# A change to a kernel

A Trainium2 kernel in raw Bass for eight cores. Each change is traced through the code before it is run; then its result is given, and at the end why.

## The inputs

From the reference program:

~~~python
kernel_name = 'mk_recurrent_d1_jaxref_2048_9d3a5e'
def setup_inputs(seed: int = 0):
    np.random.seed(seed)
    _w = jnp.asarray
    def _L0_attn_setup():
        import jax, jax.numpy as jnp
        import numpy as np
        D_HEAD = 64
        WINDOW = 64
        ROPE_BASE = 10000.0
        def _rope(x):
            L, d = (x.shape[-2], x.shape[-1])
            half = d // 2
            inv_freq = 1.0 / ROPE_BASE ** (jnp.arange(half, dtype=jnp.float32) / half)
            ang = jnp.arange(L, dtype=jnp.float32)[:, None] * inv_freq
            cos, sin = (jnp.cos(ang), jnp.sin(ang))
            x1, x2 = (x[..., :half], x[..., half:])
            return jnp.concatenate([x1 * cos - x2 * sin, x1 * sin + x2 * cos], axis=-1)
        key = jax.random.key(seed)
        ks = jax.random.split(key, 4)
        B, L, D, H = (4, 2048, 2048, 2048)
        nh = H // D_HEAD
        S = 16
        u = jax.random.normal(ks[0], (B, L, D), jnp.float32)
        Wqkv = jax.random.normal(ks[1], (3 * H, D), jnp.float32) / np.sqrt(D)
        bqkv = jnp.zeros((3 * H,), jnp.float32)
        Wo = jax.random.normal(ks[2], (D, H), jnp.float32) / np.sqrt(H)
        bo = jnp.zeros((D,), jnp.float32)
        sinks = jax.random.normal(ks[3], (nh, S, D_HEAD), jnp.float32) / np.sqrt(D_HEAD)
        return {'u': u, 'Wqkv': Wqkv, 'bqkv': bqkv, 'Wo': Wo, 'bo': bo, 'sinks': sinks}
    _L0_attn_in = _L0_attn_setup()
    def _L0_ffn_setup():
        import jax, jax.numpy as jnp
        import numpy as np
        HIDDEN = 2048
        INTER = 8192
        BATCH, LOCAL_SEQ = (2, 4096)
        key = jax.random.key(seed)
        k1, k2, k3 = jax.random.split(key, 3)
        h_shard = jax.random.normal(k1, (BATCH, LOCAL_SEQ, HIDDEN), dtype=jnp.float32)
        w_gate_up = jax.random.normal(k2, (2 * INTER, HIDDEN), dtype=jnp.float32) * 0.02
        w_down = jax.random.normal(k3, (HIDDEN, INTER), dtype=jnp.float32) * 0.02
        return {'h_shard': h_shard, 'w_gate_up': w_gate_up, 'w_down': w_down}
    _L0_ffn_in = _L0_ffn_setup()
    _d = {
        "L0_attn_u": _L0_attn_in["u"],
        "L0_attn_Wqkv": _L0_attn_in["Wqkv"],
        "L0_attn_bqkv": _L0_attn_in["bqkv"],
        "L0_attn_Wo": _L0_attn_in["Wo"],
        "L0_attn_bo": _L0_attn_in["bo"],
        "L0_attn_sinks": _L0_attn_in["sinks"],
        "L0_ffn_w_gate_up": _L0_ffn_in["w_gate_up"],
        "L0_ffn_w_down": _L0_ffn_in["w_down"],
    }
    _x0 = _d["L0_attn_u"]
    _d["L0_attn_u"] = jax.random.normal(jax.random.fold_in(jax.random.key(seed), 1), (2, 4096, 2048), dtype=_x0.dtype)
    del _x0
    return _d
~~~

## The kernel

This version passes the check below. Parts that the changes do not touch are left out, as marked.

~~~python
import numpy as np
from contextlib import ExitStack
import concourse.bass as bass
import concourse.mybir as mybir
from concourse.bass_utils import run_bass_kernel_spmd
F32 = mybir.dt.float32
BF16 = mybir.dt.bfloat16
AF = mybir.ActivationFunctionType
OP = mybir.AluOpType
B, L, D = 2, 4096, 2048
NCORE = 8
TOK = 1024
HALO = 64
EXT = TOK + 2 * HALO
NT = EXT // 128
DH = 64
NH = 32
NS = 16
NEG = 1.0e30
NQUAD = 8
WIN = 208
LAG = 6
NU = 128
NRING = 6
NGRP = 64
NBLK = 8
LAST_TICK = NU + LAG
M1, M3, M4, M7, M5, M2, M6 = range(7)
W_FFN = NQUAD * 6
W_OUT = W_FFN + NBLK * 24
W_ALL = W_OUT + 16
def w_group(i):
    return W_FFN + 24 * (i // 8) + 2 * (i % 8)
def w_down(b, op):
    return W_FFN + 24 * b + 16 + op
def build_program2():
    nc = bass.Bass("TRN2", target_bir_lowering=False)
    d_u = nc.dram_tensor("u_ext", [EXT, D], F32, kind="ExternalInput").ap()
    d_xt = nc.dram_tensor("x_feat", [D, TOK], F32, kind="ExternalInput").ap()
    d_wqkv = nc.dram_tensor("wqkv_pack", [48, 128, 2048], F32, kind="ExternalInput").ap()
    d_wo = nc.dram_tensor("wo_pack", [16, 128, 2048], F32, kind="ExternalInput").ap()
    d_wgu = nc.dram_tensor("wgu_pack", [128, 128, 2048], F32, kind="ExternalInput").ap()
    d_wd = nc.dram_tensor("wd_pack", [64, 128, 2048], F32, kind="ExternalInput").ap()
    d_bias = nc.dram_tensor("bias_pc", [128, 64], F32, kind="ExternalInput").ap()
    d_sinkt = nc.dram_tensor("sinks_t", [128, 16 * NS], F32, kind="ExternalInput").ap()
    d_sinkn = nc.dram_tensor("sinks_n", [NS, 2048], F32, kind="ExternalInput").ap()
    d_ck = nc.dram_tensor("ck", [128, EXT], F32, kind="ExternalInput").ap()
    d_sk = nc.dram_tensor("sk", [128, EXT], F32, kind="ExternalInput").ap()
    d_masks = nc.dram_tensor("masks", [128, 4 * 128], F32, kind="ExternalInput").ap()
    d_ident = nc.dram_tensor("ident", [128, 128], F32, kind="ExternalInput").ap()
    d_consts = nc.dram_tensor("consts", [128, 4], F32, kind="ExternalInput").ap()
    d_out = nc.dram_tensor("out", [D, TOK], F32, kind="ExternalOutput").ap()
    d_oscr = nc.dram_tensor("o_scr", [16, 128, TOK], BF16, kind="Internal").ap()
    with ExitStack() as glob:
        eg = glob.enter_context
        def sem(name):
            return eg(nc.semaphore(name))
        base = 16512
        def at(name, off, shape, dt):
            return nc.alloc_sbuf_tensor_at(name, shape, dt, offset=base + off)
        O_XN, O_RING, O_CONST, O_S, O_T = 0, 36864, 61440, 69632, 94208
        O_SNAP, O_G, O_H, O_GSB, O_X = 104448, 110592, 118784, 135168, 200704
        xn = at("xn", O_XN, [128, 16, EXT], BF16)
        ring = [at(f"ring{i}", O_RING + 4096 * i, [128, 2048], BF16) for i in range(NRING)]
        c0 = O_CONST
        bias = at("bias", c0, [128, 64], F32)
        ident = at("id_bf", c0 + 256, [128, 128], BF16)
# ... lines 68 to 88 left out
        st_k = [at("st_k0", O_G + 4096, [128, EXT], BF16), at("st_k1", O_X + 9088, [128, EXT], BF16)]
        ck_t = at("ck_t", O_H, [128, EXT], F32)
        sk_t = at("sk_t", O_H + 4608, [128, EXT], F32)
        st_v = [at(f"st_v{i}", O_H + 9216 + 2304 * i, [128, EXT], BF16) for i in range(2)]
        cq_t = at("cq_t", O_S + 16384, [128, TOK], F32)
        sq_t = at("sq_t", O_S + 20480, [128, TOK], F32)
        o_att = O_GSB
        q_bd = [at(f"q_bd{i}", o_att + 26176 * i, [128, 2, 16, 128], BF16) for i in range(2)]
        k_f = [at(f"k_f{i}", o_att + 8192 + 26176 * i, [128, 2, NT, 144], BF16) for i in range(2)]
        v_t = [at(f"v_t{i}", o_att + 13376 + 26176 * i, [128, NT, 256], BF16) for i in range(2)]
# ... lines 99 to 109 left out
        bank = [eg(nc.psum_tensor(f"bank{i}", [128, 512], F32)) for i in range(6)]
        sT = ExitStack()
        tbank = [sT.enter_context(nc.psum_tensor(f"tbank{i}", [128, 8, 128], BF16)) for i in range(2)]
        sT.close()
        bank += [eg(nc.psum_tensor(f"bank{i + 6}", [128, 512], F32)) for i in range(2)]
# ... lines 115 to 124 left out
        s_xt = sem("xn_turned")
# ... lines 126 to 128 left out
        s_w = [sem(f"w_loaded{i}") for i in range(NRING)]
        s_mm = sem("proj_done")
        s_rope = sem("rotated")
        s_comb = sem("rope_summed")
        s_vev = sem("v_evicted")
        s_ks = sem("sinks_copied")
        s_qst = [sem(f"q_staged{i}") for i in range(2)]
        s_kst = [sem(f"k_staged{i}") for i in range(2)]
        s_vt = [sem(f"v_turned{i}") for i in range(2)]
        s_e = [sem(f"e_copied{i}") for i in range(2)]
        s_sc = sem("scores_done")
        s_mk = sem("scores_masked")
# ... lines 141 to 145 left out
        s_pv = sem("pv_done")
# ... lines 147 to 164 left out
        s_add = sem("residual_added")
        s_out = [sem(f"out_stored{i}") for i in range(3)]
        QA, QB, KA, KB, V0, V1 = range(6)
        order0 = [(KA, 0), (KB, 0), (QA, 0), (QB, 0), (KA, 1), (KB, 1), (V0, 0), (V0, 1), (V1, 0),
                  (V1, 1), (QA, 1), (QB, 1), (KA, 2), (KB, 2), (V0, 2), (V1, 2)]
        order1 = [(QA, 0), (QB, 0), (QA, 1), (QB, 1), (KA, 0), (KB, 0), (KA, 1), (KB, 1), (KA, 2),
                  (KB, 2), (V0, 0), (V0, 1), (V0, 2), (V1, 0), (V1, 1), (V1, 2)]
        unit = [(g,) + x for g in range(NQUAD) for x in (order1 if g else order0)]
        is_v = [1 if x[1] >= V0 else 0 for x in unit]
        v_upto = [sum(is_v[:n + 1]) for n in range(len(unit))]
        qk_upto = [n + 1 - v_upto[n] for n in range(len(unit))]
        end_of = {}
        for n, (g, w, part) in enumerate(unit):
            end_of[g, w] = n
        NV = 6
        def span(w, part):
            return (HALO + 512 * part, 512) if w in (QA, QB) else (384 * part, 384)
        beside = [[] for _ in range(16 * NQUAD)]
        step = 0
        for n in range(16, 16 * NQUAD):
            if n < 20:
                continue
            g, k = n // 16, n % 16
            beside[n].append(step)
            step += 1
            if 2 <= g <= 5 and k == 8:
                beside[n].append(step)
                step += 1
        assert step == NU - 16
        def ticks_at(q):
            k = NU - 16 + q // 2
            return [k] if q % 2 == 0 and k < LAST_TICK else []
        def early(i):
            return i < 6
# ... lines 199 to 206 left out
        def act_n(j, x):
            return 4 * j + {"12": 1, "11": 2, "21": 3, "22": 4}[x]
        def pool_h(j):
            return 2 * (j + 1) + 2 * min(j + 1, 3)
        def pool_g(j, x):
            return pool_h(j - 1) + (1 if x == "11" else 2)
        def load_u(s, i):
            if i >= 4:
                s.wait_ge(s_xn, i - 3)
            s.dma_start(out=u_buf[i % 4][:], in_=d_u[i * 128:(i + 1) * 128, :]).then_inc(s_u[i % 4], 16)
        def stage_q(s, g, j):
            if j == 0:
                s.wait_ge(s_comb, 5 * g + (4 if g == 0 else 2))
                if g >= 2:
                    s.wait_ge(s_sc, 16 * (g - 1))
                if g <= 1:
                    s.wait_ge(s_zst, 3)
            for half in range(2):
                h, lo = j // 2, (j // 2) * 64 + half * 32
                s.dma_start(out=q_bd[g % 2][lo:lo + 32, j % 2, :, 64 * h:64 * h + 64],
                            in_=st_q[half][32 * j:32 * j + 32, :].rearrange("p (n q) -> p n q", n=16)
                            ).then_inc(s_qst[g % 2], 16)
        def stage_k(s, g, j):
            if j == 0:
                s.wait_ge(s_comb, 5 * g + 5)
                if g >= 2:
                    s.wait_ge(s_sc, 16 * (g - 1))
            for half in range(2):
                lo = (j // 2) * 64 + half * 32
                s.dma_start(out=k_f[g % 2][lo:lo + 32, j % 2, :, 0:128],
                            in_=st_k[half][32 * j:32 * j + 32, :].rearrange("p (t c) -> p t c", t=NT)
                            ).then_inc(s_kst[g % 2], 16)
        def turn_v(s, g, pp):
            s.wait_ge(s_vev, NV * g + ((5 + pp) if g == 0 else 3 * (pp + 1)))
            if g >= 2:
                s.wait_ge(s_pv, 16 * (g - 1))
            s.dma_start_transpose(out=v_t[g % 2][:, :, pp * 128:(pp + 1) * 128],
                                  in_=st_v[pp][:]).then_inc(s_vt[pp], 16)
        def copy_sinks(s, g):
            if g >= 2:
                s.wait_ge(s_pv, 16 * (g - 1))
            if g <= 1:
                s.wait_ge(s_zero, 1)
                s.wait_ge(s_msk, 48)
            s.dma_start(out=e_lo[g % 2][0:NS, :, :],
                        in_=sinkn[:, g * 256:(g + 1) * 256].unsqueeze(1).to_broadcast([NS, 8, 256])
                        ).then_inc(s_e[g % 2], 16)
            s.dma_start(out=e_hi[g % 2][112:128, :, :],
                        in_=sinkn[:, g * 256:(g + 1) * 256].unsqueeze(1).to_broadcast([NS, 8, 256])
                        ).then_inc(s_e[g % 2], 16)
        def copy_e(s, g):
            s.wait_ge(s_vt[0], 16 * (g + 1))
            s.wait_ge(s_vt[1], 16 * (g + 1))
            s.dma_start(out=e_lo[g % 2][16:80, :, :], in_=v_t[g % 2][0:64, 1:9, :]).then_inc(s_e[g % 2], 16)
            s.dma_start(out=e_hi[g % 2][48:112, :, :], in_=v_t[g % 2][64:128, 0:8, :]).then_inc(s_e[g % 2], 16)
        def turn_p(s, u):
            s.wait_ge(s_nm, u + 1)
            if u >= 6:
                s.wait_ge(s_pv, u - 5)
            s.dma_start_transpose(out=p_t[u % 6][:], in_=p_bf[u % 6][:]).then_inc(s_pt[u % 6], 16)
        def store_o(s, c):
            s.wait_ge(s_oev, 8 * (c + 1))
            s.dma_start(out=d_oscr[c], in_=o_buf[c % 2][:]).then_inc(s_ost[c % 2], 16)
        def tick_sync(s, k):
            if 0 <= k - 1 < NU:
                turn_p(s, k - 1)
            if k >= LAG + 9 and (k - LAG - 9) % 8 == 0:
                store_o(s, (k - LAG - 9) // 8)
        def run_sync(s):
            s.dma_start(out=consts[:], in_=d_consts).then_inc(s_cst, 16)
            load_u(s, 0)
            load_u(s, 1)
            s.dma_start(out=bias[:], in_=d_bias).then_inc(s_cst, 16)
            load_u(s, 2)
            s.wait_ge(s_u[2], 16)
            load_u(s, 3)
            s.dma_start(out=ck_t[:], in_=d_ck).then_inc(s_tab, 16)
            s.dma_start(out=sk_t[:], in_=d_sk).then_inc(s_tab, 16)
            for i in range(4, NT):
                load_u(s, i)
            for j in range(4):
                stage_q(s, 0, j)
            for j in range(4):
                stage_k(s, 0, j)
            copy_sinks(s, 0)
            turn_v(s, 0, 0)
            turn_v(s, 0, 1)
            copy_e(s, 0)
            for n in range(16, 16 * NQUAD):
                g, k = n // 16, n % 16
                for x in beside[n]:
                    tick_sync(s, x)
                if k in (5, 6, 7, 8):
                    stage_q(s, g, k - 5)
                if k in (11, 12, 13, 14):
                    stage_k(s, g, k - 11)
                if k == 9:
                    copy_sinks(s, g)
                if k == 15:
                    turn_v(s, g, 0)
                if k == 1 and g >= 2:
                    turn_v(s, g - 1, 1)
                if k == 3 and g >= 2:
                    copy_e(s, g - 1)
            for q in range(7 * NBLK):
                for k in ticks_at(q):
                    tick_sync(s, k)
                    if k == NU - 16:
                        turn_v(s, NQUAD - 1, 1)
                    if k == NU - 14:
                        copy_e(s, NQUAD - 1)
            store_o(s, 15)
            s.wait_ge(s_p, 7 * NGRP)
# ... lines 320 to 336 left out
        def load_w(p, w):
            o = w - NRING
            if o >= W_OUT:
                p.wait_ge(s_op, 2 * (o - W_OUT + 1))
            elif o >= W_FFN and (o - W_FFN) % 24 >= 16:
                b, op = (o - W_FFN) // 24, (o - W_FFN) % 24 - 16
                p.wait_ge(s_dn, 32 * b + 4 * (op + 1))
            elif o >= W_FFN:
                i = 8 * ((o - W_FFN) // 24) + ((o - W_FFN) % 24) // 2
                p.wait_ge(s_p, 7 * i + M2 + 1)
                p.wait_ge(s_ws, 5 * (i + 1))
            elif o >= 0:
                p.wait_ge(s_mm, end_of[o // 6, o % 6] + 1)
            if w >= W_OUT:
                src = d_wo[w - W_OUT]
            elif w >= W_FFN and (w - W_FFN) % 24 >= 16:
                src = d_wd[8 * ((w - W_FFN) // 24) + (w - W_FFN) % 24 - 16]
            elif w >= W_FFN:
                src = d_wgu[16 * ((w - W_FFN) // 24) + (w - W_FFN) % 24]
            else:
                src = d_wqkv[w]
            p.dma_start(out=ring[w % NRING][:], in_=src).then_inc(s_w[w % NRING], 16)
        def rope_sum(p, g, m, is_q, part):
            lo, ln = (512 * part, 512) if is_q else (384 * part, 384)
            st = st_q if is_q else st_k
            r = rot[4 * (m % 2):4 * (m % 2) + 4]
            p.wait_ge(s_rope, 2 * (m + 1))
            if g >= 1:
                p.wait_ge((s_qst if is_q else s_kst)[(g - 1) % 2], 128 * ((g - 1) // 2 + 1))
            p.tensor_tensor(st[0][:, lo:lo + ln], r[0][:, 0:ln], r[2][:, 0:ln], OP.subtract)
            p.tensor_tensor(st[1][:, lo:lo + ln], r[1][:, 0:ln], r[3][:, 0:ln], OP.add).then_inc(s_comb, 1)
        def lay_sinks(p, g):
            if g == 0:
                p.wait_ge(s_msk, 48)
            if g >= 2:
                p.wait_ge(s_sc, 16 * (g - 1))
            p.tensor_copy(k_f[g % 2][:, :, :, 128:144],
                          sinkt[:, 2 * g:2 * g + 2, :].unsqueeze(2).to_broadcast([128, 2, NT, NS])
                          ).then_inc(s_ks, 1)
        def norm_p(p, k):
            if 0 <= k - 1 < NU:
                u = k - 1
                p.wait_ge(s_rc, u + 1)
                p.tensor_tensor(p_bf[u % 6][:, 0:WIN], p_bf[u % 6][:, 0:WIN],
                                rinv[u % 3][:, 0:1].to_broadcast([128, WIN]), OP.mult)
                p.tensor_tensor(p_bf[u % 6][:, 304:512], p_bf[u % 6][:, 304:512],
                                rinv[u % 3][:, 1:2].to_broadcast([128, WIN]), OP.mult).then_inc(s_nm, 1)
        def group_pool(p, i, r):
# ... lines 385 to 391 left out
            if r in (M2, M6):
                x, sn, gt, ch, lo = ("11", snap3, gate[0], 0, 0) if r == M2 else ("22", snap1, gate[3], 1, 512)
                if up:
# ... lines 395 to 399 left out
                    if j % 4 == 0 and j >= 4:
                        p.wait_ge(s_dn, 32 * (j // 4))
                    if j == 0:
                        p.wait_ge(s_vt[0], 16 * NQUAD)
                        p.wait_ge(s_vt[1], 16 * NQUAD)
                    p.tensor_tensor(hid[:, 2 * (j % 4) + ch, lo:lo + 512], sn[:], gt[:], OP.mult).then_inc(s_hp, 1)
                elif early(i):
                    p.wait_ge(s_act, act_n(j, x))
# ... lines 408 to 411 left out
        def run_gpsimd(p):
# ... lines 413 to 442 left out
            rope_sum(p, 0, 4, False, 2)
            for w in (KA, KB, V0, V1):
                load_w(p, 6 + w)
            for n in range(16, 16 * NQUAD):
                g, k = n // 16, n % 16
                for x in beside[n]:
                    norm_p(p, x)
                if k in (2, 4):
# ... lines 451 to 457 left out
                if k == 11:
                    load_w(p, 6 * (g + 1) + KA)
                    load_w(p, 6 * (g + 1) + KB)
                if k == 14:
                    load_w(p, 6 * (g + 1) + V0)
                if k == 0 and g >= 2:
                    load_w(p, 6 * g + V1)
            load_w(p, 6 * NQUAD + V1)
            for b in range(NBLK):
                for i in range(8 * b, 8 * b + 8):
                    for r in range(7):
# ... lines 469 to 477 left out
        def turn_x(t, i):
            t.wait_ge(s_xn, i + 1)
            for hf in range(2):
                if i >= 1:
                    t.wait_ge(s_xt, 2 * (i - 1) + hf + 1)
                for kc in range(8):
                    c = (8 * hf + kc) * 128
                    ins = t.transpose(tbank[hf][:, kc, :], xn_bf[i % 2][:, c:c + 128], ident[:])
                ins.then_inc(s_tr, 1)
        def proj(t, n):
            g, w, part = unit[n]
            lo, ln = span(w, part)
            t.wait_ge(s_w[w], 16 * (g + 1))
            if n >= 4 and is_v[n - 4]:
                t.wait_ge(s_vev, v_upto[n - 4])
            elif n >= 4:
                t.wait_ge(s_rope, qk_upto[n - 4])
            if g == 0:
                t.wait_ge(s_xt, 2 * ((lo + ln + 127) // 128))
            for kc in range(16):
                ins = t.matmul(bank[n % 4][:, 0:ln], ring[w][:, kc * 128:(kc + 1) * 128],
                               xn[:, kc, lo:lo + ln], start=(kc == 0), stop=(kc == 15))
            ins.then_inc(s_mm, 1)
        def scores(t, u):
            g, pp, x = u // 16, (u // 8) % 2, u % 8
            if u >= 2:
                t.wait_ge(s_ex, u - 1)
            if u % 16 == 0:
                t.wait_ge(s_qst[g % 2], 128 * (g // 2 + 1))
                t.wait_ge(s_kst[g % 2], 128 * (g // 2 + 1))
                t.wait_ge(s_ks, g + 1)
            keys = k_f[g % 2][:, pp].rearrange("p t c -> p (t c)")
            for e in range(2):
                n = 2 * x + e
                k0 = 144 * x + 64 * e
                ins = t.matmul(bank[4 + u % 2][:, e * WIN:(e + 1) * WIN],
                               q_bd[g % 2][:, pp, n, :],
                               keys[:, k0:k0 + WIN], start=True, stop=True)
            ins.then_inc(s_sc, 1)
        def values(t, u):
# ... lines 518 to 522 left out
            else:
                t.wait_ge(s_xt, 2 * NT)
            if x == 0:
                t.wait_ge(s_vt[pp], 16 * (g + 1))
                t.wait_ge(s_e[g % 2], 64 * (g // 2 + 1))
            pt, o = p_t[u % 6], bank[6 + u % 2]
            t.matmul(o[:, 0:128], v_t[g % 2][:, x, cols], pt[:, 0, :], start=True, stop=False)
            t.matmul(o[:, 0:128], e_lo[g % 2][0:80, x, cols], pt[0:80, 1, :], start=False, stop=True)
            t.matmul(o[:, 128:256], v_t[g % 2][:, x + 1, cols], pt[:, 3, :], start=True, stop=False)
            t.matmul(o[:, 128:256], e_hi[g % 2][:, x, cols], pt[:, 2, :], start=False,
                     stop=True).then_inc(s_pv, 1)
        def tick_tensor(t, k):
            if k < NU:
                scores(t, k)
            if 0 <= k - LAG:
                values(t, k - LAG)
# ... lines 539 to 605 left out
        def run_tensor(t):
# ... lines 607 to 618 left out
            proj(t, 5)
            turn_x(t, 6)
            proj(t, 6)
            proj(t, 7)
            turn_x(t, 7)
            proj(t, 8)
            proj(t, 9)
            turn_x(t, 8)
            for n in range(10, 16):
                proj(t, n)
            for n in range(16, 16 * NQUAD):
                proj(t, n)
                for k in beside[n]:
                    tick_tensor(t, k)
# ... lines 633 to 642 left out
        def norm_stats(v, i):
            v.wait_ge(s_u[i % 4], 16 * (i // 4 + 1))
            for x in range(4):
                v.bn_stats(stats[:, i % 2, 6 * x:6 * x + 6], u_buf[i % 4][:, 512 * x:512 * (x + 1)])
            v.drain()
            v.bn_aggr(mv[:, i, :], stats[:, i % 2, :]).then_inc(s_mv, 1)
        def norm_apply(v, i):
            v.wait_ge(s_std, i + 1)
            v.reciprocal(rstd[:, i:i + 1], std[:, i:i + 1])
            v.drain()
            if i >= 2:
                v.wait_ge(s_tr, 2 * (i - 1))
            v.tensor_scalar(xn_bf[i % 2][:], u_buf[i % 4][:], mv[:, i, 0:1], rstd[:, i:i + 1],
                            OP.subtract, OP.mult).then_inc(s_xn, 1)
        def rotate(v, n):
            g, w, part = unit[n]
            lo, ln = span(w, part)
            second = w in (QB, KB)
            m = (qk_upto[n] - 1) // 2
            r = rot[4 * (m % 2) + (2 if second else 0):]
            if w in (QA, QB):
                ct, st = cq_t[:, 512 * part:512 * part + 512], sq_t[:, 512 * part:512 * part + 512]
                b = bias[:, 4 * g + w:4 * g + w + 1]
            else:
                ct, st = ck_t[:, lo:lo + ln], sk_t[:, lo:lo + ln]
                b = bias[:, 4 * g + w:4 * g + w + 1]
            if second:
                ct, st = st, ct
            v.wait_ge(s_mm, n + 1)
            if m >= 2:
                v.wait_ge(s_comb, m - 1)
            v.scalar_tensor_tensor(r[0][:, 0:ln], bank[n % 4][:, 0:ln], b, ct, OP.add, OP.mult)
            v.scalar_tensor_tensor(r[1][:, 0:ln], bank[n % 4][:, 0:ln], b, st, OP.add,
                                   OP.mult).then_inc(s_rope, 1)
        def tick_vector(v, k):
            if k < NU:
                x = k % 8
                v.wait_ge(s_sc, k + 1)
                mk = slice(0, 2) if x == 0 else slice(2, 4) if x == 7 else slice(1, 3)
                sb = bank[4 + k % 2]
                edge = bass.AP(tensor=sb[:].tensor, offset=0, ap=[[512, 128], [WIN, 2], [144, 2], [1, 64]])
                v.tensor_tensor(edge, edge, masks[:, mk, :, :], OP.add).then_inc(s_mk, 1)
                v.wait_ge(s_mk, k + 1)
                if k >= 3:
                    v.wait_ge(s_ex, k - 2)
                v.tensor_reduce(nmax[k % 3][:], sb[:, 0:2 * WIN].rearrange("p (e c) -> p e c", e=2),
                                mybir.AxisListType.X, OP.min).then_inc(s_mx, 1)
        def recip_vector(v, k):
            if 0 <= k - 1 < NU:
                u = k - 1
                v.wait_ge(s_ex, u + 1)
                if u >= 3:
                    v.wait_ge(s_nm, u - 2)
                v.reciprocal(rinv[u % 3][:], rsum[u % 3][:]).then_inc(s_rc, 1)
        def weight_sum(v, i, x):
            n1, n2 = ring[w_group(i) % NRING], ring[(w_group(i) + 1) % NRING]
            b11, b21, b12, b22 = n1[:, 0:1024], n1[:, 1024:2048], n2[:, 0:1024], n2[:, 1024:2048]
            in0, in1, op = [(b11, b22, OP.add), (b12, b22, OP.subtract), (b21, b11, OP.subtract),
                            (b21, b22, OP.add), (b11, b12, OP.add)][x]
            for w in (w_group(i), w_group(i) + 1):
                v.wait_ge(s_w[w % NRING], 16 * (w // NRING + 1))
            if i >= 1:
                v.wait_ge(s_p, 7 * (i - 1) + (M1, M3, M4, M7, M6)[x] + 1)
            else:
                v.wait_ge(s_comb, 5 * NQUAD)
            v.tensor_tensor(wsum[x][:], in0, in1, op).then_inc(s_ws, 1)
        def group_vector(v, i, r):
# ... lines 710 to 714 left out
            if r in (M5, M2):
# ... lines 716 to 722 left out
                if up:
                    gt = gate[1 if x1 == "12" else 2]
                    if early(i):
                        v.wait_ge(s_dv, names[i - 1, "g" + x1])
                    else:
                        v.wait_ge(s_act, act_n(j, x1))
                    if j == 0:
                        v.wait_ge(s_vt[0], 16 * NQUAD)
                        v.wait_ge(s_vt[1], 16 * NQUAD)
                    v.tensor_tensor(hid[:, half + ch, lo:lo + 512], bk[:], gt[:], OP.mult).then_inc(s_dv, 1)
            if r in (M5, M6):
                sn, bk, x = (snap3, a, "11") if r == M5 else (snap1, d, "22")
                v.wait_ge(s_dv, names[i, "t" if r == M5 else "u"])
                if r == M6:
                    v.wait_ge(s_p, 7 * i + M6 + 1)
                v.tensor_tensor(sn[:], bk[:], sn[:], OP.add).then_inc(s_dv, 1)
                if not up and early(i):
                    x1, gt, bk2 = ("12", gate[1], bb) if r == M5 else ("21", gate[2], c)
# ... lines 741 to 744 left out
        def run_vector(v):
# ... lines 746 to 768 left out
            rotate(v, 5)
            norm_stats(v, 7)
            norm_apply(v, 7)
            norm_stats(v, 8)
            norm_apply(v, 8)
            for n in range(10, 14):
                rotate(v, n)
            v.wait_ge(s_msk, 48)
            for n in range(16, 16 * NQUAD):
                g, k = n // 16, n % 16
                for x in beside[n]:
                    recip_vector(v, x)
                    tick_vector(v, x)
                if not is_v[n]:
                    rotate(v, n)
                if g == NQUAD - 1 and k == 10:
                    v.tensor_tensor(xs1[:], a11, a22, OP.add).then_inc(s_xs, 1)
                if g == NQUAD - 1 and k == 11:
                    v.tensor_tensor(xs2[:], a21, a22, OP.add).then_inc(s_xs, 1)
                if g == NQUAD - 1 and k == 12:
                    v.tensor_tensor(xs5[:], a11, a12, OP.add).then_inc(s_xs, 1)
                if g == NQUAD - 1 and k >= 14:
                    for x in range(3 * (k - 14), min(5, 3 * (k - 14) + 3)):
                        weight_sum(v, 0, x)
            v.wait_ge(s_mm, 16 * NQUAD)
            v.wait_ge(s_xs, 3)
            v.tensor_tensor(a12, a12, a22, OP.subtract).then_inc(s_xs, 1)
            v.tensor_tensor(a21, a21, a11, OP.subtract).then_inc(s_xs, 1)
# ... lines 797 to 836 left out
        def root(sc, i):
            sc.wait_ge(s_mv, i + 1)
            sc.activation(std[:, i:i + 1], mv[:, i, 1:2], AF.Sqrt, bias=consts[:, 0:1]).then_inc(s_std, 1)
        def evict_x(sc, i):
            for hf in range(2):
                sc.wait_ge(s_tr, 2 * i + hf + 1)
                sc.activation(xn[:, 8 * hf:8 * hf + 8, i * 128:(i + 1) * 128], tbank[hf][:],
                              AF.Copy).then_inc(s_xt, 1)
        def evict_v(sc, n):
            g, w, part = unit[n]
            pp = w - V0
            sc.wait_ge(s_mm, n + 1)
            if g >= 1:
                sc.wait_ge(s_vt[pp], 16 * g)
            sc.activation(st_v[pp][:, 384 * part:384 * part + 384], bank[n % 4][:, 0:384], AF.Identity,
                          bias=bias[:, 32 + 2 * g + pp:33 + 2 * g + pp]).then_inc(s_vev, 1)
        def tick_scalar(sc, k):
            if 0 <= k - LAG:
                u = k - LAG
                c, x = u // 8, u % 8
                sc.wait_ge(s_pv, u + 1)
                if c >= 2 and x == 0:
                    sc.wait_ge(s_ost[c % 2], 16 * (c // 2))
                src = bank[6 + u % 2][:, 0:256].rearrange("p (e h q) -> p e h q", e=2, h=2)
                for h in range(2):
                    dst = o_buf[c % 2][64 * h:64 * h + 64, 128 * x:128 * x + 128]
                    ins = sc.activation(dst.rearrange("p (e q) -> p e q", e=2),
                                        src[64 * h:64 * h + 64, :, h, :], AF.Copy)
                ins.then_inc(s_oev, 1)
            if k < NU:
                sb = bank[4 + k % 2]
                sc.wait_ge(s_mx, k + 1)
                if k >= 6:
                    sc.wait_ge(s_pt[k % 6], 16 * (k // 6))
                else:
                    sc.wait_ge(s_zero, 1)
                if k >= 3:
                    sc.wait_ge(s_rc, k - 2)
                sc.activation(p_bf[k % 6][:, 0:WIN], sb[:, 0:WIN], AF.Exp, bias=nmax[k % 3][:, 0:1],
                              scale=-1.0, accum_out=rsum[k % 3][:, 0:1])
                sc.activation(p_bf[k % 6][:, 304:512], sb[:, WIN:2 * WIN], AF.Exp, bias=nmax[k % 3][:, 1:2],
                              scale=-1.0, accum_out=rsum[k % 3][:, 1:2]).then_inc(s_ex, 1)
# ... lines 879 to 910 left out
        def gated(sc, i, x, gt, src):
            if early(i):
                n = act_n(i // 2, x)
                sc.activation(gt[:], src[:], AF.Tanh, scale=0.5).then_inc(s_th, 1)
                sc.wait_ge(s_th, n)
                sc.activation(gt[:], gt[:], AF.Identity, scale=0.5, bias=consts[:, 1:2]).then_inc(s_act, 1)
            else:
                sc.activation(gt[:], src[:], AF.Silu).then_inc(s_act, 1)
        def run_scalar(sc):
            sc.wait_ge(s_cst, 32)
            sc.activation(warm[:], consts[:, 0:1], AF.Sqrt)
            for i in range(6):
                root(sc, i)
                evict_x(sc, i)
            root(sc, 6)
            evict_x(sc, 6)
            root(sc, 7)
            evict_v(sc, 6)
            evict_v(sc, 7)
            evict_x(sc, 7)
            root(sc, 8)
            evict_v(sc, 8)
            evict_v(sc, 9)
            evict_x(sc, 8)
            evict_v(sc, 14)
            evict_v(sc, 15)
            for n in range(16, 16 * NQUAD):
                for k in beside[n]:
                    tick_scalar(sc, k)
                if is_v[n]:
                    evict_v(sc, n)
            for b in range(NBLK):
                for i in range(8 * b, 8 * b + 8):
                    for r in range(7):
                        group_scalar(sc, i, r)
                        for k in ticks_at(7 * i + r):
                            tick_scalar(sc, k)
            for oc in range(16):
                sc.wait_ge(s_acc, 32 * (NBLK - 1) + 4 * (oc // 2) + 3 + oc % 2)
                sc.activation(g_sb[:, oc, :], g_sb[:, oc, :], AF.Silu).then_inc(s_sg, 1)
# ... lines 951 to 956 left out
def _pack(w):
    n = w.shape[0] // 128
    return np.ascontiguousarray(w.reshape(n, 128, 16, 128).transpose(0, 3, 2, 1)).reshape(n, 128, 2048)
def _prep_inputs(L0_attn_u, L0_attn_Wqkv, L0_attn_bqkv, L0_attn_Wo, L0_attn_bo,
# ... lines 961 to 963 left out
    bqkv = np.asarray(L0_attn_bqkv, dtype=np.float32)
# ... lines 965 to 969 left out
    rows = []
# ... lines 971 to 975 left out
    rows = np.stack(rows)
# ... lines 977 to 984 left out
    bias_pc = np.zeros((128, 64), np.float32)
    for g in range(8):
        for w in range(4):
            bias_pc[:, 4 * g + w] = bqkv[rows[6 * g + w]]
        for pp in range(2):
            bias_pc[:, 32 + 2 * g + pp] = bqkv[rows[6 * g + 4 + pp]]
    bias_pc[:, 48:64] = bo.reshape(16, 128).T
    sinks_t = np.ascontiguousarray(sinks.reshape(16, 2, NS, DH).transpose(1, 3, 0, 2)).reshape(128, 16 * NS)
    sinks_n = np.ascontiguousarray(sinks.transpose(1, 0, 2)).reshape(NS, 2048)
# ... lines 994 to 999 left out
    def rope_tables(pos):
        ang = (inv32[:, None] * pos.astype(np.float32)).astype(np.float32)
        c = np.cos(ang.astype(np.float64)).astype(np.float32)
        sn = np.sin(ang.astype(np.float64)).astype(np.float32)
        return np.ascontiguousarray(np.tile(c, (4, 1))), np.ascontiguousarray(np.tile(sn, (4, 1)))
# ... lines 1005 to 1007 left out
    def edges(m):
        return np.concatenate([m[:, 0:64], m[:, 128:192]], axis=1)
    in_maps = []
    for c in range(NCORE):
# ... lines 1012 to 1014 left out
        lo, hi = max(0, start - HALO), min(L, start + TOK + HALO)
        u_ext[lo - (start - HALO):hi - (start - HALO)] = u[b, lo:hi]
        ck, sk = rope_tables(np.clip(start - HALO + np.arange(EXT), 0, L - 1))
        first, last = band.copy(), band.copy()
# ... lines 1019 to 1023 left out
        in_maps.append(dict(
            u_ext=u_ext, x_feat=np.ascontiguousarray(u[b, start:start + TOK].T),
            wqkv_pack=wqkv_pack, wo_pack=wo_pack, wgu_pack=wgu_pack, wd_pack=wd_pack,
            bias_pc=bias_pc, sinks_t=sinks_t, sinks_n=sinks_n, ck=ck, sk=sk,
            masks=np.ascontiguousarray(masks), ident=ident, consts=consts,
        ))
    return in_maps
def kernel(L0_attn_u, L0_attn_Wqkv, L0_attn_bqkv, L0_attn_Wo, L0_attn_bo,
           L0_attn_sinks, L0_ffn_w_gate_up, L0_ffn_w_down):
    in_maps = _prep_inputs(L0_attn_u, L0_attn_Wqkv, L0_attn_bqkv, L0_attn_Wo,
                           L0_attn_bo, L0_attn_sinks, L0_ffn_w_gate_up,
                           L0_ffn_w_down)
    nc = build_program2()
    res = run_bass_kernel_spmd(nc, in_maps, core_ids=list(range(NCORE)))
    out = np.empty((B, L, D), np.float32)
    for c in range(NCORE):
        b, q4 = c // 4, c % 4
        out[b, q4 * TOK:(q4 + 1) * TOK] = res.results[c]["out"].T
    return out
~~~

## The check

Each version is built for the chip and then run in the instruction-level simulator with its race detector on. The run must end, and the outputs must be finite and agree with the reference within bounds. A version can fail by a data race, a semaphore race, a deadlock, NaN or inf, wrong values, a read of memory that it has not written, or a refusal by the build. The simulator fills memory that was never written with NaN and refuses most reads of bytes that still belong to an earlier tile. The race detector takes semaphore waits and drains, with what follows from them, as order. Queue order serves between TensorE's matmuls and transposes, except in the row-tile case below; on another engine it does not order a compute instruction's write after an earlier compute instruction's read, whatever the distance. It also counts as data races, when nothing orders them, two engines on one PSUM bank and 32-partition quadrant, reads included; two matmuls from different row tiles of one tiling mode into one bank and quadrant; and two Pool instructions in which different Q7 cores both read or both write the same 16 partitions, the cores being counted from each operand's start partition. A wait on an engine's compute instruction covers its earlier compute instructions. Most reads of SBUF or PSUM bytes last written under another tensor's name are refused, padding included.

## Change 1, to the kernel above

~~~diff
--- before.py
+++ after.py
@@ -18,6 +18,7 @@
 NS = 16
 NEG = 1.0e30
 NQUAD = 8
+UQ = 15
 WIN = 208
 LAG = 6
 NU = 128
@@ -42,6 +43,7 @@
     d_wgu = nc.dram_tensor("wgu_pack", [128, 128, 2048], F32, kind="ExternalInput").ap()
     d_wd = nc.dram_tensor("wd_pack", [64, 128, 2048], F32, kind="ExternalInput").ap()
     d_bias = nc.dram_tensor("bias_pc", [128, 64], F32, kind="ExternalInput").ap()
+    d_bv = nc.dram_tensor("bias_v", [1, 2048], F32, kind="ExternalInput").ap()
     d_sinkt = nc.dram_tensor("sinks_t", [128, 16 * NS], F32, kind="ExternalInput").ap()
     d_sinkn = nc.dram_tensor("sinks_n", [NS, 2048], F32, kind="ExternalInput").ap()
     d_ck = nc.dram_tensor("ck", [128, EXT], F32, kind="ExternalInput").ap()
@@ -61,7 +63,9 @@
         O_XN, O_RING, O_CONST, O_S, O_T = 0, 36864, 61440, 69632, 94208
         O_SNAP, O_G, O_H, O_GSB, O_X = 104448, 110592, 118784, 135168, 200704
         xn = at("xn", O_XN, [128, 16, EXT], BF16)
-        ring = [at(f"ring{i}", O_RING + 4096 * i, [128, 2048], BF16) for i in range(NRING)]
+        blocks = at("ring", O_RING, [128, NRING, 2048], BF16)
+        ring = [blocks[:, i, :] for i in range(NRING)]
+        ring_v = blocks[:, 4:6, :]
         c0 = O_CONST
         bias = at("bias", c0, [128, 64], F32)
         ident = at("id_bf", c0 + 256, [128, 128], BF16)
@@ -89,7 +93,7 @@
         st_k = [at("st_k0", O_G + 4096, [128, EXT], BF16), at("st_k1", O_X + 9088, [128, EXT], BF16)]
         ck_t = at("ck_t", O_H, [128, EXT], F32)
         sk_t = at("sk_t", O_H + 4608, [128, EXT], F32)
-        st_v = [at(f"st_v{i}", O_H + 9216 + 2304 * i, [128, EXT], BF16) for i in range(2)]
+        vb = [at(f"vb{i}", O_H + 9216 + 1024 * i, [128, 256], F32) for i in range(2)]
         cq_t = at("cq_t", O_S + 16384, [128, TOK], F32)
         sq_t = at("sq_t", O_S + 20480, [128, TOK], F32)
         o_att = O_GSB
@@ -134,7 +138,7 @@
         s_ks = sem("sinks_copied")
         s_qst = [sem(f"q_staged{i}") for i in range(2)]
         s_kst = [sem(f"k_staged{i}") for i in range(2)]
-        s_vt = [sem(f"v_turned{i}") for i in range(2)]
+        s_vb = [sem(f"v_bias_loaded{i}") for i in range(2)]
         s_e = [sem(f"e_copied{i}") for i in range(2)]
         s_sc = sem("scores_done")
         s_mk = sem("scores_masked")
@@ -165,10 +169,10 @@
         s_add = sem("residual_added")
         s_out = [sem(f"out_stored{i}") for i in range(3)]
         QA, QB, KA, KB, V0, V1 = range(6)
-        order0 = [(KA, 0), (KB, 0), (QA, 0), (QB, 0), (KA, 1), (KB, 1), (V0, 0), (V0, 1), (V1, 0),
-                  (V1, 1), (QA, 1), (QB, 1), (KA, 2), (KB, 2), (V0, 2), (V1, 2)]
+        order0 = [(KA, 0), (KB, 0), (QA, 0), (QB, 0), (KA, 1), (KB, 1), (V0, 0), (V0, 1), (V0, 2),
+                  (QA, 1), (QB, 1), (KA, 2), (KB, 2), (V0, 3), (V0, 4)]
         order1 = [(QA, 0), (QB, 0), (QA, 1), (QB, 1), (KA, 0), (KB, 0), (KA, 1), (KB, 1), (KA, 2),
-                  (KB, 2), (V0, 0), (V0, 1), (V0, 2), (V1, 0), (V1, 1), (V1, 2)]
+                  (KB, 2), (V0, 0), (V0, 1), (V0, 2), (V0, 3), (V0, 4)]
         unit = [(g,) + x for g in range(NQUAD) for x in (order1 if g else order0)]
         is_v = [1 if x[1] >= V0 else 0 for x in unit]
         v_upto = [sum(is_v[:n + 1]) for n in range(len(unit))]
@@ -176,20 +180,20 @@
         end_of = {}
         for n, (g, w, part) in enumerate(unit):
             end_of[g, w] = n
-        NV = 6
+            if w == V0:
+                end_of[g, V1] = n
+        NV = 5
         def span(w, part):
             return (HALO + 512 * part, 512) if w in (QA, QB) else (384 * part, 384)
-        beside = [[] for _ in range(16 * NQUAD)]
+        beside = [[] for _ in range(UQ * NQUAD)]
         step = 0
-        for n in range(16, 16 * NQUAD):
-            if n < 20:
-                continue
-            g, k = n // 16, n % 16
-            beside[n].append(step)
-            step += 1
-            if 2 <= g <= 5 and k == 8:
-                beside[n].append(step)
-                step += 1
+        for g, many in zip(range(1, NQUAD), (12, 17, 17, 17, 17, 16, 16)):
+            first = 4 if g == 1 else 0
+            for k in range(first, UQ):
+                upto = many * (k + 1 - first) // (UQ - first)
+                while step < sum((12, 17, 17, 17, 17, 16, 16)[:g - 1]) + upto:
+                    beside[UQ * g + k].append(step)
+                    step += 1
         assert step == NU - 16
         def ticks_at(q):
             k = NU - 16 + q // 2
@@ -236,12 +240,11 @@
                 s.dma_start(out=k_f[g % 2][lo:lo + 32, j % 2, :, 0:128],
                             in_=st_k[half][32 * j:32 * j + 32, :].rearrange("p (t c) -> p t c", t=NT)
                             ).then_inc(s_kst[g % 2], 16)
-        def turn_v(s, g, pp):
-            s.wait_ge(s_vev, NV * g + ((5 + pp) if g == 0 else 3 * (pp + 1)))
+        def load_vb(s, g):
             if g >= 2:
-                s.wait_ge(s_pv, 16 * (g - 1))
-            s.dma_start_transpose(out=v_t[g % 2][:, :, pp * 128:(pp + 1) * 128],
-                                  in_=st_v[pp][:]).then_inc(s_vt[pp], 16)
+                s.wait_ge(s_vev, NV * (g - 1))
+            s.dma_start(out=vb[g % 2][:], in_=d_bv[:, 256 * g:256 * g + 256].to_broadcast([128, 256])
+                        ).then_inc(s_vb[g % 2], 16)
         def copy_sinks(s, g):
             if g >= 2:
                 s.wait_ge(s_pv, 16 * (g - 1))
@@ -255,8 +258,7 @@
                         in_=sinkn[:, g * 256:(g + 1) * 256].unsqueeze(1).to_broadcast([NS, 8, 256])
                         ).then_inc(s_e[g % 2], 16)
         def copy_e(s, g):
-            s.wait_ge(s_vt[0], 16 * (g + 1))
-            s.wait_ge(s_vt[1], 16 * (g + 1))
+            s.wait_ge(s_vev, NV * (g + 1))
             s.dma_start(out=e_lo[g % 2][16:80, :, :], in_=v_t[g % 2][0:64, 1:9, :]).then_inc(s_e[g % 2], 16)
             s.dma_start(out=e_hi[g % 2][48:112, :, :], in_=v_t[g % 2][64:128, 0:8, :]).then_inc(s_e[g % 2], 16)
         def turn_p(s, u):
@@ -282,6 +284,8 @@
             load_u(s, 3)
             s.dma_start(out=ck_t[:], in_=d_ck).then_inc(s_tab, 16)
             s.dma_start(out=sk_t[:], in_=d_sk).then_inc(s_tab, 16)
+            load_vb(s, 0)
+            load_vb(s, 1)
             for i in range(4, NT):
                 load_u(s, i)
             for j in range(4):
@@ -289,11 +293,9 @@
             for j in range(4):
                 stage_k(s, 0, j)
             copy_sinks(s, 0)
-            turn_v(s, 0, 0)
-            turn_v(s, 0, 1)
             copy_e(s, 0)
-            for n in range(16, 16 * NQUAD):
-                g, k = n // 16, n % 16
+            for n in range(UQ, UQ * NQUAD):
+                g, k = n // UQ, n % UQ
                 for x in beside[n]:
                     tick_sync(s, x)
                 if k in (5, 6, 7, 8):
@@ -302,18 +304,14 @@
                     stage_k(s, g, k - 11)
                 if k == 9:
                     copy_sinks(s, g)
-                if k == 15:
-                    turn_v(s, g, 0)
-                if k == 1 and g >= 2:
-                    turn_v(s, g - 1, 1)
-                if k == 3 and g >= 2:
+                if k == 10 and g + 1 < NQUAD:
+                    load_vb(s, g + 1)
+                if k == 2 and g >= 2:
                     copy_e(s, g - 1)
             for q in range(7 * NBLK):
                 for k in ticks_at(q):
                     tick_sync(s, k)
-                    if k == NU - 16:
-                        turn_v(s, NQUAD - 1, 1)
-                    if k == NU - 14:
+                    if k == NU - 15:
                         copy_e(s, NQUAD - 1)
             store_o(s, 15)
             s.wait_ge(s_p, 7 * NGRP)
@@ -400,8 +398,7 @@
                     if j % 4 == 0 and j >= 4:
                         p.wait_ge(s_dn, 32 * (j // 4))
                     if j == 0:
-                        p.wait_ge(s_vt[0], 16 * NQUAD)
-                        p.wait_ge(s_vt[1], 16 * NQUAD)
+                        p.wait_ge(s_vev, NV * NQUAD)
                     p.tensor_tensor(hid[:, 2 * (j % 4) + ch, lo:lo + 512], sn[:], gt[:], OP.mult).then_inc(s_hp, 1)
                 elif early(i):
                     p.wait_ge(s_act, act_n(j, x))
@@ -443,8 +440,8 @@
             rope_sum(p, 0, 4, False, 2)
             for w in (KA, KB, V0, V1):
                 load_w(p, 6 + w)
-            for n in range(16, 16 * NQUAD):
-                g, k = n // 16, n % 16
+            for n in range(UQ, UQ * NQUAD):
+                g, k = n // UQ, n % UQ
                 for x in beside[n]:
                     norm_p(p, x)
                 if k in (2, 4):
@@ -458,10 +455,10 @@
                 if k == 11:
                     load_w(p, 6 * (g + 1) + KA)
                     load_w(p, 6 * (g + 1) + KB)
-                if k == 14:
-                    load_w(p, 6 * (g + 1) + V0)
                 if k == 0 and g >= 2:
+                    load_w(p, 6 * g + V0)
                     load_w(p, 6 * g + V1)
+            load_w(p, 6 * NQUAD + V0)
             load_w(p, 6 * NQUAD + V1)
             for b in range(NBLK):
                 for i in range(8 * b, 8 * b + 8):
@@ -486,17 +483,27 @@
                 ins.then_inc(s_tr, 1)
         def proj(t, n):
             g, w, part = unit[n]
-            lo, ln = span(w, part)
             t.wait_ge(s_w[w], 16 * (g + 1))
             if n >= 4 and is_v[n - 4]:
                 t.wait_ge(s_vev, v_upto[n - 4])
             elif n >= 4:
                 t.wait_ge(s_rope, qk_upto[n - 4])
-            if g == 0:
-                t.wait_ge(s_xt, 2 * ((lo + ln + 127) // 128))
-            for kc in range(16):
-                ins = t.matmul(bank[n % 4][:, 0:ln], ring[w][:, kc * 128:(kc + 1) * 128],
-                               xn[:, kc, lo:lo + ln], start=(kc == 0), stop=(kc == 15))
+            if w == V0:
+                t.wait_ge(s_w[V1], 16 * (g + 1))
+                tiles = range(2 * part, min(2 * part + 2, NT))
+                if g == 0:
+                    t.wait_ge(s_xt, 2 * (tiles[-1] + 1))
+                for x, i in enumerate(tiles):
+                    for kc in range(16):
+                        ins = t.matmul(bank[n % 4][:, 256 * x:256 * x + 256], xn[:, kc, 128 * i:128 * i + 128],
+                                       ring_v[:, :, kc * 128:(kc + 1) * 128], start=(kc == 0), stop=(kc == 15))
+            else:
+                lo, ln = span(w, part)
+                if g == 0:
+                    t.wait_ge(s_xt, 2 * ((lo + ln + 127) // 128))
+                for kc in range(16):
+                    ins = t.matmul(bank[n % 4][:, 0:ln], ring[w][:, kc * 128:(kc + 1) * 128],
+                                   xn[:, kc, lo:lo + ln], start=(kc == 0), stop=(kc == 15))
             ins.then_inc(s_mm, 1)
         def scores(t, u):
             g, pp, x = u // 16, (u // 8) % 2, u % 8
@@ -523,7 +530,7 @@
             else:
                 t.wait_ge(s_xt, 2 * NT)
             if x == 0:
-                t.wait_ge(s_vt[pp], 16 * (g + 1))
+                t.wait_ge(s_vev, NV * (g + 1))
                 t.wait_ge(s_e[g % 2], 64 * (g // 2 + 1))
             pt, o = p_t[u % 6], bank[6 + u % 2]
             t.matmul(o[:, 0:128], v_t[g % 2][:, x, cols], pt[:, 0, :], start=True, stop=False)
@@ -619,14 +626,13 @@
             proj(t, 5)
             turn_x(t, 6)
             proj(t, 6)
+            turn_x(t, 7)
             proj(t, 7)
-            turn_x(t, 7)
             proj(t, 8)
-            proj(t, 9)
             turn_x(t, 8)
-            for n in range(10, 16):
+            for n in range(9, UQ):
                 proj(t, n)
-            for n in range(16, 16 * NQUAD):
+            for n in range(UQ, UQ * NQUAD):
                 proj(t, n)
                 for k in beside[n]:
                     tick_tensor(t, k)
@@ -674,6 +680,16 @@
             v.scalar_tensor_tensor(r[0][:, 0:ln], bank[n % 4][:, 0:ln], b, ct, OP.add, OP.mult)
             v.scalar_tensor_tensor(r[1][:, 0:ln], bank[n % 4][:, 0:ln], b, st, OP.add,
                                    OP.mult).then_inc(s_rope, 1)
+        def evict_v(v, n):
+            g, w, part = unit[n]
+            nt = min(2, NT - 2 * part)
+            v.wait_ge(s_mm, n + 1)
+            v.wait_ge(s_vb[g % 2], 16 * (g // 2 + 1))
+            if g >= 2:
+                v.wait_ge(s_pv, 16 * (g - 1))
+            v.tensor_tensor(v_t[g % 2][:, 2 * part:2 * part + nt, :],
+                            bank[n % 4][:, 0:256 * nt].rearrange("p (t c) -> p t c", t=nt),
+                            vb[g % 2][:].unsqueeze(1).to_broadcast([128, nt, 256]), OP.add).then_inc(s_vev, 1)
         def tick_vector(v, k):
             if k < NU:
                 x = k % 8
@@ -726,9 +742,6 @@
                         v.wait_ge(s_dv, names[i - 1, "g" + x1])
                     else:
                         v.wait_ge(s_act, act_n(j, x1))
-                    if j == 0:
-                        v.wait_ge(s_vt[0], 16 * NQUAD)
-                        v.wait_ge(s_vt[1], 16 * NQUAD)
                     v.tensor_tensor(hid[:, half + ch, lo:lo + 512], bk[:], gt[:], OP.mult).then_inc(s_dv, 1)
             if r in (M5, M6):
                 sn, bk, x = (snap3, a, "11") if r == M5 else (snap1, d, "22")
@@ -769,17 +782,24 @@
             rotate(v, 5)
             norm_stats(v, 7)
             norm_apply(v, 7)
+            evict_v(v, 6)
             norm_stats(v, 8)
             norm_apply(v, 8)
-            for n in range(10, 14):
+            evict_v(v, 7)
+            evict_v(v, 8)
+            for n in range(9, 13):
                 rotate(v, n)
+            evict_v(v, 13)
+            evict_v(v, 14)
             v.wait_ge(s_msk, 48)
-            for n in range(16, 16 * NQUAD):
-                g, k = n // 16, n % 16
+            for n in range(UQ, UQ * NQUAD):
+                g, k = n // UQ, n % UQ
                 for x in beside[n]:
                     recip_vector(v, x)
                     tick_vector(v, x)
-                if not is_v[n]:
+                if is_v[n]:
+                    evict_v(v, n)
+                else:
                     rotate(v, n)
                 if g == NQUAD - 1 and k == 10:
                     v.tensor_tensor(xs1[:], a11, a22, OP.add).then_inc(s_xs, 1)
@@ -790,7 +810,7 @@
                 if g == NQUAD - 1 and k >= 14:
                     for x in range(3 * (k - 14), min(5, 3 * (k - 14) + 3)):
                         weight_sum(v, 0, x)
-            v.wait_ge(s_mm, 16 * NQUAD)
+            v.wait_ge(s_mm, UQ * NQUAD)
             v.wait_ge(s_xs, 3)
             v.tensor_tensor(a12, a12, a22, OP.subtract).then_inc(s_xs, 1)
             v.tensor_tensor(a21, a21, a11, OP.subtract).then_inc(s_xs, 1)
@@ -842,14 +862,6 @@
                 sc.wait_ge(s_tr, 2 * i + hf + 1)
                 sc.activation(xn[:, 8 * hf:8 * hf + 8, i * 128:(i + 1) * 128], tbank[hf][:],
                               AF.Copy).then_inc(s_xt, 1)
-        def evict_v(sc, n):
-            g, w, part = unit[n]
-            pp = w - V0
-            sc.wait_ge(s_mm, n + 1)
-            if g >= 1:
-                sc.wait_ge(s_vt[pp], 16 * g)
-            sc.activation(st_v[pp][:, 384 * part:384 * part + 384], bank[n % 4][:, 0:384], AF.Identity,
-                          bias=bias[:, 32 + 2 * g + pp:33 + 2 * g + pp]).then_inc(s_vev, 1)
         def tick_scalar(sc, k):
             if 0 <= k - LAG:
                 u = k - LAG
@@ -919,26 +931,12 @@
         def run_scalar(sc):
             sc.wait_ge(s_cst, 32)
             sc.activation(warm[:], consts[:, 0:1], AF.Sqrt)
-            for i in range(6):
+            for i in range(NT):
                 root(sc, i)
                 evict_x(sc, i)
-            root(sc, 6)
-            evict_x(sc, 6)
-            root(sc, 7)
-            evict_v(sc, 6)
-            evict_v(sc, 7)
-            evict_x(sc, 7)
-            root(sc, 8)
-            evict_v(sc, 8)
-            evict_v(sc, 9)
-            evict_x(sc, 8)
-            evict_v(sc, 14)
-            evict_v(sc, 15)
-            for n in range(16, 16 * NQUAD):
+            for n in range(UQ, UQ * NQUAD):
                 for k in beside[n]:
                     tick_scalar(sc, k)
-                if is_v[n]:
-                    evict_v(sc, n)
             for b in range(NBLK):
                 for i in range(8 * b, 8 * b + 8):
                     for r in range(7):
@@ -986,8 +984,6 @@
     for g in range(8):
         for w in range(4):
             bias_pc[:, 4 * g + w] = bqkv[rows[6 * g + w]]
-        for pp in range(2):
-            bias_pc[:, 32 + 2 * g + pp] = bqkv[rows[6 * g + 4 + pp]]
     bias_pc[:, 48:64] = bo.reshape(16, 128).T
     sinks_t = np.ascontiguousarray(sinks.reshape(16, 2, NS, DH).transpose(1, 3, 0, 2)).reshape(128, 16 * NS)
     sinks_n = np.ascontiguousarray(sinks.transpose(1, 0, 2)).reshape(NS, 2048)
@@ -1024,7 +1020,7 @@
         in_maps.append(dict(
             u_ext=u_ext, x_feat=np.ascontiguousarray(u[b, start:start + TOK].T),
             wqkv_pack=wqkv_pack, wo_pack=wo_pack, wgu_pack=wgu_pack, wd_pack=wd_pack,
-            bias_pc=bias_pc, sinks_t=sinks_t, sinks_n=sinks_n, ck=ck, sk=sk,
+            bias_pc=bias_pc, bias_v=bqkv[None, 4096:6144].copy(), sinks_t=sinks_t, sinks_n=sinks_n, ck=ck, sk=sk,
             masks=np.ascontiguousarray(masks), ident=ident, consts=consts,
         ))
     return in_maps
~~~

### Trace

1. The diff, in order.
- `UQ = 15` is the new unit count per group.
- Input `bias_v` [1, 2048] is added.
- Six ring tensors become one `blocks`, with `ring_v` as slots 4 and 5.
- `st_v` becomes `vb[2]`, [128, 256] F32.
- `s_vt` becomes `s_vb`.
- Unit orders, `end_of[g, V1]`, `NV = 5` and `beside` are rewritten.
- `turn_v` becomes `load_vb`, and `copy_e` waits on `s_vev`.
- Sync, Pool and Tensor loops run in steps of `UQ`; the V0 loads move.
- `hid` waits change in Pool and go from Vector.
- `proj` has a V branch, and `values` waits on `s_vev`.
- `evict_v` moves from Scalar to Vector and writes `v_t`.
- The Vector wait becomes `s_mm, UQ * NQUAD`.
- The host drops bias columns 32 to 47 and adds `bias_v`.

2. V projection layout. Is the product the same V? `_pack` puts W[m, kc*128+k] at partition k, column kc*128+m. Stationary `xn[:, kc, 128*i:128*i+128]` and moving `ring_v[:, :, kc*128:(kc+1)*128]` ([128, 2, 128]) give tokens by 256 features. The order is V0's 128 then V1's 128, matching `v_t[:, tile, 256]`. Two 256-column F32 outputs fill one 2 KiB bank exactly. The second tile's `start=True` clears the whole bank's bits, but the first tile's 16 matmuls are already issued and finished accumulating. The Trainium skill's PSUM page says such a clear touches bits and not data, so the first tile's values survive.

3. Bias. `bqkv` is all zeros in the inputs, so its row order cannot change a value. Each `vb` is 1024 bytes at O_H+9216 and +10240, inside the 4608 bytes that `st_v` held. The placement of `u_buf` is left out. `evict_v` reads PSUM once and SBUF once, which VectorE allows, and writes bf16 to SBUF, also legal.

4. Group 0 waits. The units are 0..5 K/Q, 6..8 V, 9..12 Q/K, 13..14 V.
- `proj(6)` needs `s_xt` 4 and `s_rope` 3; `proj(7)` needs 8 and 4; `proj(8)` needs 12 and 5.
- `proj(10)` needs `s_vev` 1 from unit 6; `proj(12)` needs 3.
- Vector runs `norm_apply(7)`, `evict_v(6)`, norm 8, `evict_v(7)`, `evict_v(8)`. `proj(6)` stands ahead of `turn_x(7)`, so `evict_v(6)` does not wait on norm 8.
- Scalar's `root(8)` follows `evict_x(7)`, fed by `turn_x(7)`, which needs `s_xn` 8 from `norm_apply(7)`. No cycle appears.
- Part 4 covers only tile 8, and `nt` is 1.

5. Reuse of `v_t` and `vb`. For g >= 2, `evict_v` waits for `s_pv` 16*(g-1), so all values of group g-2 are finished. Those waited for `s_e`, hence for `copy_e`'s reads of `v_t` too. `load_vb(g)` waits for `s_vev` 5*(g-1), the last eviction of group g-2. Each parity of `s_vb` has at most one load outstanding. Both reuses are ordered.

6. The removed Vector wait before `hid`. Vector now reads `vb` itself; does queue order have to serve for the write after it? On the early path `v.wait_ge(s_dv, names[i - 1, "g" + x1])` waits for a later Vector instruction, which covers the evictions. Pool has `s_vev` 40. That suspicion is closed.

7. Attention schedule. Cumulative ticks are 12, 29, 46, 63, 80, 96, 112, so the assert holds. In group 2, `stage_q` at k=5 needs `s_sc` 16; tick 15 is the fourth and falls at k=3. `copy_sinks` at k=9 needs `s_pv` 16; tick 21 falls at k=8. In group 6, tick 80 scores group 5, staged by k=14 of group 5. Values of group 5 start at tick 86, after `copy_e` at k=2. For group 7, `copy_e` rides on tick 113, ahead of values at 118.

8. Weight loads. `load_w(6g+V0)` and V1 at k=0 wait for `s_mm` 15g, and are needed at unit 15g+10. KA and KB at k=11 wait for 15g+9 and 15g+10. The two loads after the loop supply slots 4 and 5 for the FFN. Lines 451 to 457 are left out.

9. The end of Vector's unit loop. The unchanged code is
`if g == NQUAD - 1 and k >= 14:` / `for x in range(3 * (k - 14), min(5, 3 * (k - 14) + 3)):` / `weight_sum(v, 0, x)`.
With 16 units, k=14 gave x = 0, 1, 2 and k=15 gave x = 3, 4. Now `n % UQ` never exceeds 14, so k=14 gives 0, 1, 2 and nothing gives 3 and 4. The diff adds no other call with i = 0. Any call in the left-out lines is unchanged, and the old loop already made all five sums.

10. What follows? `wsum[3]` (M7) and `wsum[4]` (M6) are unwritten for FFN group 0, and `s_ws` stays two short: three instead of five before group 1. `weight_sum(1, 0)` waits only for `s_p` 1 and the slots of group 1, whose loads are issued at k=11 of group 7. It would raise `s_ws` to 4 and `weight_sum(1, 1)` to 5. A threshold count for M7 could thus be met by the wrong sum, after which Tensor reads `wsum[3]`, never written under that name. The wait `s_comb, 5 * NQUAD` in `weight_sum` suggests those bytes formerly belonged to rope scratch, a read the simulator refuses.

11. Can it stall instead? `product` and the calls of `weight_sum` for later groups in `group_vector` are left out. If Vector first waits for a product at or beyond M7 before `weight_sum(1, 0)`, Tensor and Vector wait on each other. If execution somehow went on, the total is 318 of 320, and any full-count wait for group 63 would never be met.

12. Weighing. The two lost sums are certain on every schedule. Nothing earlier in the printed lines fails. The sums' own waits are per product (`7 * (i - 1) + (M1, M3, M4, M7, M6)[x] + 1`), which fits their being issued between products. The likeliest first event is therefore Tensor's M7 of group 0 reading the unwritten `wsum[3]`; a deadlock is the second possibility. The forecast is a failure by a read of unwritten or foreign bytes.

Verdict before the run: it reads memory that it has not written, or goes out of bounds (chance of passing: 4 in 100).

### Result

The version read memory that it had not written, or went out of bounds.

~~~text
RuntimeError: Attempt to read data for sbuf tensor ws3_71 (id: 34) accessed memory that's potentially conflicting with
  - rot3_85 (line 62, 
~~~

## Trying a fix

Steps 9 and 10 found this fault: `ws3_71` is `wsum[3]`, the M7 operand, whose bytes `rot3_85` also names; the message is cut there. `UQ = 15` removed k=15. All five sums must precede the FFN; k=14 keeps the first sum's position, whereas k=13 could meet `s_comb` too early.

~~~diff
--- before.py
+++ after.py
@@ -808,6 +808,6 @@
                 if g == NQUAD - 1 and k == 12:
                     v.tensor_tensor(xs5[:], a11, a12, OP.add).then_inc(s_xs, 1)
-                if g == NQUAD - 1 and k >= 14:
-                    for x in range(3 * (k - 14), min(5, 3 * (k - 14) + 3)):
+                if g == NQUAD - 1 and k == UQ - 1:
+                    for x in range(5):
                         weight_sum(v, 0, x)
             v.wait_ge(s_mm, UQ * NQUAD)
~~~

All five sums are issued at the last unit, so `s_ws` ends at 320 and `wsum[3]` and `wsum[4]` are written before use. Their waits are those that the first three already pass. No space total changes. The main risk is a hidden second fault: `evict_v(6)` now writes `v_t[0]` before tile 8's normalization, and the placement of `u_buf` is left out. A left-out count of 16 units is less likely. Chance of passing: 77 in 100.

The patched version passed the check.

The pass confirms that issuing all five sums of group 0 cures the fault; the patched version was not run on a chip. It gives up only the spread of these sums over two units. Two reasons were too strong: each sum has to precede its own product, not "the FFN", and the warning against k=13 was a guess: it rests on the left-out Pool lines that raise `s_comb`.

## Why change 1 failed

The deciding rule is the check's own: most reads of SBUF or PSUM bytes last written under another tensor's name are refused. Before the change, k reached 15, so the literal 14 in the loop's condition left room for every sum. A chip would likely be harmed: nothing in the printed code fills `wsum[3]` before M7 of group 0, so that product would multiply leftover rope data (not run, and `product` is left out).

The trace in hindsight. The forecast was right. Step 9 decided it, and step 10 carried it to the rope scratch. Steps 10 to 12 rested on the left-out `product` and group code for the `s_ws` threshold and the order of events. The result settles step 11's doubt: the refused read came before any stall.

To carry over. When a change shortens a loop, as here from 16 units to 15 a group, check every unchanged condition on the loop index, and count that the work hung on its last positions is still issued in full.
